# A change to a kernel

A Trainium2 kernel in raw Bass. Each change is traced through the code before it is run; then its result is given, and at the end why.

## The inputs

From the reference program:

~~~python
kernel_name = 'mk_conv_seq_d2_conv_nhwc128_r4_c4fa64'
~~~

The reference program's inputs, by name, type and shape:

~~~text
x: float32 [1, 64, 64, 32]
L0_conv_tm_ln_in_w: float32 [2, 32]
L0_conv_tm_ln_in_b: float32 [2, 32]
L0_conv_tm_ap_w: float32 [2, 32, 32]
L0_conv_tm_ap_b: float32 [2, 32]
L0_conv_tm_ag_w: float32 [2, 32, 32]
L0_conv_tm_ag_b: float32 [2, 32]
L0_conv_tm_bp_w: float32 [2, 32, 32]
L0_conv_tm_bp_b: float32 [2, 32]
L0_conv_tm_bg_w: float32 [2, 32, 32]
L0_conv_tm_bg_b: float32 [2, 32]
L0_conv_tm_g_w: float32 [2, 32, 32]
L0_conv_tm_g_b: float32 [2, 32]
L0_conv_tm_lnout_w: float32 [2, 32]
L0_conv_tm_lnout_b: float32 [2, 32]
L0_conv_tm_zo_w: float32 [2, 32, 32]
L0_conv_tm_zo_b: float32 [2, 32]
L0_conv_ta_ln_w: float32 [2, 32]
L0_conv_ta_ln_b: float32 [2, 32]
L0_conv_ta_q_w: float32 [2, 32, 128]
L0_conv_ta_k_w: float32 [2, 32, 128]
L0_conv_ta_v_w: float32 [2, 32, 128]
L0_conv_ta_b_w: float32 [2, 32, 4]
L0_conv_ta_g_w: float32 [2, 32, 128]
L0_conv_ta_g_b: float32 [2, 128]
L0_conv_ta_o_w: float32 [2, 128, 32]
L0_conv_ta_o_b: float32 [2, 32]
L0_conv_pt_ln_w: float32 [32]
L0_conv_pt_ln_b: float32 [32]
L0_conv_pt_1_w: float32 [32, 128]
L0_conv_pt_1_b: float32 [128]
L0_conv_pt_2_w: float32 [128, 32]
L0_conv_pt_2_b: float32 [32]
L1_conv_w1: float32 [32, 8]
L1_conv_b1: float32 [8]
L1_conv_gamma: float32 [8]
L1_conv_beta: float32 [8]
L1_conv_mean: float32 [8]
L1_conv_var: float32 [8]
L1_conv_w2: float32 [8, 200]
L1_conv_b2: float32 [200]
~~~

## The kernel

This version passes the check below. Parts that the changes do not touch are left out, as marked.

~~~python
from contextlib import ExitStack
import concourse.bass as bass
from concourse import mybir
ALU = mybir.AluOpType
ACT = mybir.ActivationFunctionType
F32 = mybir.dt.float32
F32R = mybir.dt.float32r
AX_X = mybir.AxisListType.X
N = 64
C = 32
GB = 128 // C
RB = N // GB
F = RB * N
HALF = F // 2
HB = RB // 2
H = 4
CH = C // 2
TAPS = 25
KS = 5
PAD = KS // 2
G8 = 8
PW = N + 2 * PAD
PH = RB + 2 * PAD
VEC = {}
for _s in range(2):
    for _n in ("lnin_w", "lnin_b", "lnout_w", "lnout_b"):
        VEC[f"tm{_s}_{_n}"] = len(VEC)
    for _n in ("ln_w", "ln_b", "ob"):
        VEC[f"ta{_s}_{_n}"] = len(VEC)
for _n in ("pt_w", "pt_b", "pt_b2", "fold_tm0", "fold_tm1", "fold_pt", "bn_b1", "bn_gamma", "bn_beta", "bn_mean", "bn_var",
           "tm0_gb", "tm1_gb", "ta0_gb", "ta1_gb",
           "eps5", "eps5x16", "eps3", "mask_g0", "mask_g1", "lo_z", "lo_w", "lo_q", "lo_pair", "lo_row"):
# ... lines 33 to 36 left out
CONST = ("center", "mean", "ident", "bdscale", "pair")
def build_program(nc, z_rows, z_cols, vecs, consts, selrow, tm_w, tm_rows, ta_w, ta_qk, pt_w, inv_w1, inv_w2, out):
    with ExitStack() as ctx:
        def sb(name, cols, dt=F32, parts=128):
            return ctx.enter_context(nc.sbuf_tensor(name, [parts, cols], dt))
        signals = {}
        NORMS = ("tm0_ln", "tm0_lng", "tm0_lno", "tm1_ln", "tm1_lno", "ta0_ln")
        RAISES = {"abproj": 8, "abtanh": 8, "ab": 8, "t": 4, "tB_act": 1, "tB_dve": 1, "bhi": 1, "braw": 32, "bias_hop": 16,
                  "yproj": 8, "y_act": 4, "y_dve": 4, "vproj": 8, "v_act": 4, "v_dve": 4, "gates": 8, "g_act": 8, "opened": 8, "znew": 4, "oproj": 4}
        RAISES.update({k: 16 for k in ("scores", "max", "lowered", "exp", "sum", "rinv", "probs", "ptrans", "PT", "av")})
# ... lines 47 to 54 stand in the diff
                return "tail" + name[5:], 3 * int(name[4])
            for kind in ("tm", "ta"):
                if name[:2] == kind and name[2] in "01" and name[3] == "_":
                    return kind + name[3:], int(name[2]) * RAISES.get(name[4:], 2)
            return name, 0
        def sig(name):
            name = shared(name)[0]
            if name not in signals:
                signals[name] = ctx.enter_context(nc.semaphore(name))
            return signals[name]
        def at(name, count):
            return shared(name)[1] + count
        psum = ctx.enter_context(nc.psum_tensor("psum", [128, 8 * HALF], F32))
        bank = [psum[:, i * HALF:(i + 1) * HALF] for i in range(8)]
        z0R = sb("z0R", F)
        z0T = sb("z0T", F)
# ... lines 71 to 73 left out
        tmw = sb("tmw", 2 * 768)
        taw = sb("taw", 2 * TAW)
        ptw = sb("ptw", 4 * 128 + C)
        ivw1 = sb("ivw1", 128)
        def V(name):
            return vec[:, VEC[name]:VEC[name] + 1]
        def K(name):
# ... lines 81 to 86 stand in the diff
        wyh = sb("wyh", 2 * H * 128)
        wohalf = sb("wohalf", 2 * C)
        identr = sb("identr", 128, F32R)
        bnscale = sb("bnscale", 4)
        folded = sb("folded", 3)
# ... lines 92 to 94 left out
        Y = sb("Y", H * F)
# ... lines 96 to 100 left out
        braw = sb("braw", H * N)
        bhi = sb("bhi", H * N, F32R)
        bst = sb("bst", 2 * H * N, F32R)
# ... lines 104 to 112 left out
        sq, logv, rstd, xn = [[room[:, i * F:(i + 1) * F] for room in (lnroom, Y)] for i in range(4)]
        x = sb("x", F)
        y = sb("y", F)
        gate = sb("gate", F)
        gateR = sb("gateR", F)
        th = sb("th", F)
        xg = gateR
        abth = soft[:, 4 * HALF:5 * HALF]
        tP = og[0:64, 0:2 * F]
        tB = og[:, 2 * F:3 * F]
        upd = og[:, 3 * F:4 * F]
# ... lines 124 to 126 left out
        z1R = sb("z1R", F)
        z2R = sb("z2R", F)
        z2T, z4T, z3T = z0R, z0T, z1R
        perm = [vals[:, 0:F], vals[:, F:2 * F], gate]
        arrive = [vals[:, 2 * F:3 * F], vals[:, 3 * F:4 * F], z1T]
        qk = soft[0:32, 0:2 * 2 * H * 128]
        rowraw = gate[:, 0:4 * C]
        rowhi = th[:, 0:4 * C].bitcast(F32R)
# ... lines 135 to 139 left out
        xs = abv[:, 0:(N + 2 * PAD) * PW]
# ... lines 141 to 143 left out
        NPROD = 16
        prod = [room[:, i * F:(i + 1) * F] for room in (gth, lnroom, og) for i in range(4)] + [y, z1T, z1R, z2R]
        kbuf = [gate, th]
# ... lines 147 to 150 left out
        def half(buf, ch):
            return buf[:, ch * HALF:(ch + 1) * HALF]
# ... lines 153 to 155 left out
            return ap.rearrange("p (n g r) -> p n g r", n=HB, g=GB)
        xpad_v = xpad[:, :].rearrange("p (a b) -> p a b", b=PW)
        xs_v = xs.rearrange("p (a b) -> p a b", b=PW)
        def window(ch):
# ... lines 160 to 166 stand in the diff
        TILES = 16
        LAG_T, LAG_A, LAG_G = 3, 4, 5
        QUADS = 4
        EVICTED = [u for u in range(12) if u % 2 == 0]
# ... lines 171 to 176 left out
        VBANKS = ((0, 1, 4, 5), (0, 1, 4, 5))
        GBANKS = ((2, 3, 6, 7), (4, 5, 6, 7))
        OUT_BANK = 5
# ... lines 180 to 186 left out
        def av_pairs(u):
            b0 = av_banks(u)[0]
            return psum[:, b0 * HALF:(b0 + 2) * HALF].rearrange("p (a f) -> p a f", a=2)[:, :, 0:128].rearrange(
# ... lines 190 to 196 left out
        def gate_tile(u):
            m, g = tile_of(u)
            return gth[:, g * F + 4 * m * N:g * F + 4 * (m + 1) * N].rearrange("p (i a q) -> p i a q", i=2, a=2)
        def rows_of(buf, m):
            return buf[:, 4 * m * N:4 * (m + 1) * N]
# ... lines 202 to 211 left out
        def acc_of(unit):
            return SECOND_HALVES.index([(0 if unit == 1 else unit) in units for units in ACCUMULATE].index(True)) + 1
        def half_rows(ch):
            return slice(ch * HB * PW, (ch + 1) * HB * PW)
        def product_window(u):
            kind, i, g = UNITS[u]
            if kind == "B":
                return xpad_v[:, :, i:i + N]
            return xs_v[:, PAD + RB * g:PAD + RB * g + RB, i:i + N]
# ... lines 221 to 226 left out
        SECOND_BANKS = (4, 3)
# ... lines 228 to 230 left out
            return psum[:, (2 + 2 * (i % 3)) * HALF:(4 + 2 * (i % 3)) * HALF]
        WARM_START, WARM_LN, WARM_WEIGHTS = 3, 5, 2
        WARM_TRIANGLE, WARM_KERNEL = 2, 4
# ... lines 234 to 244 stand in the diff
        TAIL_QUARTERS = ((0, 2), (2, 3), (3, 4))
        TAIL_CENTRE, TAIL_VAR = ((0, 0), (2, 0), (6, 0)), ((1, 0), (2, 256), (7, 0))
        def tail_room(buf, k):
# ... lines 248 to 262 left out
        def _(sp):
            for ch in range(2):
                sp.dma_start(half(z0R, ch), z_rows[:, ch * HALF:(ch + 1) * HALF]).then_inc(sig(f"in_z0R_{ch}"), 16)
            sp.dma_start(tmw[:, 0:768], tm_w[:, 0:768]).then_inc(sig("in_tmw"), 16)
            sp.dma_start(z0T[:, :], z_cols).then_inc(sig("in_z0T"), 16)
            sp.wait_ge(sig("in_tmw"), at("in_tmw", 16))
            sp.dma_start(cst[:, 256:], consts[:, 256:]).then_inc(sig("in_const"), 16)
            sp.dma_start(tmw[:, 768:], tm_w[:, 768:]).then_inc(sig("in_tmw1"), 16)
            sp.dma_start(ptw[:, :], pt_w).then_inc(sig("in_ptw"), 16)
# ... lines 272 to 287 left out
            def attention(st, s):
# ... lines 289 to 291 left out
                for part in range(2):
                    sp.dma_start(braw[part * N:(part + 1) * N, :].rearrange("q (h k) -> q h k", h=H),
                                 bias_hop[s].rearrange("(h g) (r k) -> (g r) h k", h=H, k=N)).then_inc(sig(f"{st}_braw"), 16)
# ... lines 295 to 309 left out
        def _(pool):
# ... lines 311 to 322 left out
            def settle(i, name, dst, is_gate=False):
                pool.wait_ge(sig(f"{name}_arrived"), at(f"{name}_arrived", 16 * GB))
                src = arrive[i][:, :].rearrange("p (s r n) -> p r s n", s=GB, n=RB)
                dst = dst[:, :].rearrange("p (r s n) -> p r s n", s=GB, n=RB)
# ... lines 327 to 408 left out
        def _(act):
            def squares(name):
                src, dst, sset, cb, vb, w, eps = LN[name]
                for ch in range(2):
                    act.wait_ge(sig(f"{name}_centered"), at(f"{name}_centered", ch + 1))
                    nc.scalar.activation(half(sq[sset], ch), bank[cb[ch]][:, :], ACT.Square).then_inc(sig(f"{name}_sq"), 1)
            def log_variance(name, ch):
                src, dst, sset, cb, vb, w, eps = LN[name]
                act.wait_ge(sig(f"{name}_var"), at(f"{name}_var", ch + 1))
                nc.scalar.activation(half(logv[sset], ch), bank[vb[ch]][:, :], ACT.Ln, bias=V(eps)).then_inc(sig(f"{name}_logv"), 1)
            def inverse_deviation(name, ch):
                sset = LN[name][2]
                act.wait_ge(sig(f"{name}_logv"), at(f"{name}_logv", ch + 1))
                nc.scalar.activation(half(rstd[sset], ch), half(logv[sset], ch), ACT.Exp, scale=-0.5).then_inc(sig(f"{name}_rstd"), 1)
            def deviations(name):
                for ch in range(2):
                    log_variance(name, ch)
                    inverse_deviation(name, ch)
            def tail_squares(s, k):
                act.wait_ge(sig(f"tail{s}_centered"), at(f"tail{s}_centered", k + 1))
                nc.scalar.activation(tail_room(sq[0], k), tail_bank(TAIL_CENTRE[k], k), ACT.Square).then_inc(sig(f"tail{s}_sq"), 1)
            def tail_log(s, k):
                act.wait_ge(sig(f"tail{s}_var"), at(f"tail{s}_var", k + 1))
                nc.scalar.activation(tail_room(logv[0], k), tail_bank(TAIL_VAR[k], k), ACT.Ln, bias=V("eps5")).then_inc(sig(f"tail{s}_logv"), 1)
            def tail_exp(s, k):
                act.wait_ge(sig(f"tail{s}_logv"), at(f"tail{s}_logv", k + 1))
                nc.scalar.activation(tail_room(rstd[0], k), tail_room(logv[0], k), ACT.Exp, scale=-0.5).then_inc(sig(f"tail{s}_rstd"), 1)
            def layer_norm(name, then_tanh=True, loaded=False):
                if not loaded:
                    nc.scalar.preload_act_table_set("natural_log_exp_and_others")
                squares(name)
                deviations(name)
                if then_tanh:
                    nc.scalar.preload_act_table_set("exp_and_others")
# ... lines 443 to 445 left out
            squares("tm0_ln")
            act.wait_ge(sig("in_vec"), at("in_vec", 16))
            deviations("tm0_ln")
            nc.scalar.activation(bnscale[:, 0:1], V("bn_var"), ACT.Ln, bias=V("eps3")).then_inc(sig("bn_log"), 1)
            act.wait_ge(sig("bn_log"), at("bn_log", 1))
            nc.scalar.activation(bnscale[:, 1:2], bnscale[:, 0:1], ACT.Exp, scale=-0.5).then_inc(sig("bn_a"), 1)
            nc.scalar.preload_act_table_set("exp_and_others")
            def ab_tanh(st, hb):
                for g in range(GB):
                    u = GB * hb + g
                    act.wait_ge(sig(f"{st}_abproj"), at(f"{st}_abproj", u + 1))
                    if u >= 2:
# ... lines 458 to 479 stand in the diff
            ab_tanh("tm0", 0)
            ab_tanh("tm0", 1)
# ... lines 482 to 493 stand in the diff
            nc.scalar.preload_act_table_set("natural_log_exp_and_others")
            t_out("tm1")
            t_back("tm1")
            layer_norm("tm1_lno", False, loaded=True)
            def attention(st, s):
                if s == 0:
                    layer_norm("ta0_ln", loaded=True)
# ... lines 501 to 504 left out
                for ch in range(2):
                    for h in (0, 2):
                        act.wait_ge(sig(f"{st}_yproj"), at(f"{st}_yproj", 4 * ch + h + 1))
                        nc.scalar.activation(half(Y[:, h * F:(h + 1) * F], ch), bank[YBANKS[ch][h]],
# ... lines 509 to 513 left out
                def gate(ch, g):
                    act.wait_ge(sig(f"{st}_gates"), at(f"{st}_gates", GB * ch + g + 1))
                    nc.scalar.activation(gth[:, g * F + ch * HALF:g * F + (ch + 1) * HALF], bank[GBANKS[ch][g]], ACT.Tanh,
                                         bias=halfgb[:, 2 + s:3 + s], scale=0.5).then_inc(sig(f"{st}_g_act"), 1)
                def exponentials(t):
# ... lines 519 to 521 left out
                    nc.scalar.activation(E_[t % NE], bank[t % 4], ACT.Exp).then_inc(sig(f"{st}_exp"), 1)
# ... lines 523 to 557 left out
            def relu(n):
                act.wait_ge(sig("pt_hproj"), at("pt_hproj", n + 1))
                nc.scalar.activation(hid[n], hid_bank(n), ACT.Relu, bias=folded[:, 2:3]).then_inc(sig("pt_hact"), 1)
# ... lines 561 to 566 left out
            act.wait_ge(sig("folded"), 1)
# ... lines 568 to 577 left out
            for ch in range(2):
                act.wait_ge(sig("inv_zproj"), at("inv_zproj", ch + 1))
                nc.scalar.activation(half(zr, ch), bank[ch][:, :], ACT.Relu, bias=bnscale[:, 3:4],
                                     scale=bnscale[:, 2:3]).then_inc(sig("inv_zr"), 1)
            act.wait_ge(sig("b2shift"), at("b2shift", GB))
            for n, u in enumerate(ON_POOL):
# ... lines 584 to 586 left out
                nc.scalar.activation(kbuf[n % 2][:, :], kern_banks(u), ACT.Identity, bias=product_bias(u)).then_inc(sig("inv_kbuf"), 1)
            act.wait_ge(sig("inv_done"), 2)
            nc.scalar.activation(half(res, 1), bank[1][:, :], ACT.Copy).then_inc(sig("inv_result1"), 1)
            act.wait_ge(sig("inv_result1"), at("inv_result1", 1))
# ... lines 591 to 605 stand in the diff
                    dve.wait_ge(sig(f"{name}_xn"), at(f"{name}_xn", ch + 1))
                    nc.vector.tensor_scalar(half(dst, ch), half(xn[sset], ch), V(w + "_w"), V(w + "_b"),
                                            ALU.mult, ALU.add).then_inc(sig(f"{name}_x"), 1)
# ... lines 609 to 614 stand in the diff
            dve.wait_ge(sig("rows_hi"), at("rows_hi", 1))
            nc.vector.scalar_tensor_tensor(rows[:, :], rowhi.bitcast(F32), V("lo_row"), rowraw[:, :],
                                           ALU.mult, ALU.add).then_inc(sig("rows_ready"), 1)
            layer_norm("tm0_ln")
            def score_weights():
                for s in range(2):
                    dve.wait_ge(sig("qk_product"), at("qk_product", s + 1))
                    nc.vector.tensor_tensor(wyh[:, s * 512:(s + 1) * 512].rearrange("p (h m) -> p h m", h=H),
                                            bank[6 + s][:, :].rearrange("p (h m) -> p h m", h=H),
                                            K("bdscale").unsqueeze(1).broadcast_to([128, H, 128]), ALU.mult).then_inc(sig("wyh_ready"), 1)
            def attention_constants():
                dve.wait_ge(sig("in_const"), at("in_const", 16))
                nc.vector.tensor_copy(pairr[:, :], K("pair")).then_inc(sig("pair_ready"), 1)
                nc.vector.tensor_copy(identr[:, :], K("ident")).then_inc(sig("pair_ready"), 1)
            def other_weights():
# ... lines 630 to 632 left out
                nc.vector.tensor_reduce(stackid[:, :], K("ident").rearrange("p (j m) -> p m j", m=C), AX_X, ALU.add).then_inc(sig("stackid"), 1)
                dve.wait_ge(sig("w2_hi"), at("w2_hi", 1))
                nc.vector.scalar_tensor_tensor(w2s[:, :], w2hi.bitcast(F32), V("lo_w"), w2raw,
                                               ALU.mult, ALU.add).then_inc(sig("w2_ready"), 1)
            def attention_weights():
                dve.wait_ge(sig("in_taw"), at("in_taw", 16))
                for s in range(2):
                    nc.vector.tensor_scalar(wohalf[:, s * C:(s + 1) * C], taw[:, s * TAW + 272:s * TAW + 304], 0.5, None,
                                            ALU.mult).then_inc(sig("wo_ready"), 1)
                dve.wait_ge(sig("bn_a"), at("bn_a", 1))
                nc.vector.tensor_tensor(bnscale[:, 2:3], bnscale[:, 1:2], V("bn_gamma"), ALU.mult).then_inc(sig("bn_b"), 1)
                nc.vector.tensor_tensor(bnscale[:, 0:1], V("bn_b1"), V("bn_mean"), ALU.subtract).then_inc(sig("bn_b"), 1)
                dve.wait_ge(sig("bn_b"), at("bn_b", 2))
                nc.vector.scalar_tensor_tensor(bnscale[:, 3:4], bnscale[:, 0:1], bnscale[:, 2:3], V("bn_beta"),
                                               ALU.mult, ALU.add).then_inc(sig("bn_ready"), 1)
            def ab_product(st):
                for hb in range(2):
                    for g in range(GB):
                        u = GB * hb + g
                        dve.wait_ge(sig(f"{st}_abtanh"), at(f"{st}_abtanh", u + 1))
# ... lines 653 to 687 stand in the diff
                    nc.vector.tensor_tensor(half(znew, ch), half(upd, ch), half(zres, ch), ALU.add).then_inc(sig(f"{st}_z"), 1)
            ab_product("tm0")
            tm_rest("tm0", 0, gate, z0T, z1T, (), attention_constants)
            layer_norm("tm1_ln")
            ab_product("tm1")
            tm_rest("tm1", 1, gateR, z1R, z2R, ("z1_settled", "gate1_settled"), other_weights)
            def tail_norm(s, k):
                w = TAIL[s][1]
                dve.wait_ge(sig(f"tail{s}_rstd"), at(f"tail{s}_rstd", k + 1))
                if s == 1:
                    nc.vector.scalar_tensor_tensor(tail_room(x, k), tail_bank(TAIL_CENTRE[k], k), V(w + "_w"), tail_room(rstd[0], k),
                                                   ALU.mult, ALU.mult).then_inc(sig("tail1_x"), 1)
                    return
                nc.vector.tensor_tensor(tail_room(xn[0], k), tail_bank(TAIL_CENTRE[k], k), tail_room(rstd[0], k),
                                        ALU.mult).then_inc(sig("tail0_xn"), 1)
                dve.wait_ge(sig("tail0_xn"), at("tail0_xn", k + 1))
                nc.vector.tensor_scalar(tail_positions(x, s, k), by_positions(tail_room(xn[0], k), k), V(w + "_w"), V(w + "_b"),
                                        ALU.mult, ALU.add).then_inc(sig("tail0_x"), 1)
            def attention(st, s, zres, znew, others, part_of):
                if s == 0:
                    layer_norm("ta0_ln")
                    score_weights()
                def residual(m):
# ... lines 711 to 713 left out
                    src = bank[OUT_BANK][:, 0:256]
                    if part_of is cols_of:
                        src = src.rearrange("p (n r) -> p n r", r=4)
                    nc.vector.scalar_tensor_tensor(part_of(znew, m), src, V(f"{st}_ob"), part_of(zres, m),
                                                   ALU.add, ALU.add).then_inc(sig(f"{st}_znew"), 1)
# ... lines 719 to 723 left out
                for ch in range(2):
                    for h in (1, 3):
                        dve.wait_ge(sig(f"{st}_yproj"), at(f"{st}_yproj", 4 * ch + h + 1))
                        nc.vector.tensor_copy(half(Y[:, h * F:(h + 1) * F], ch), bank[YBANKS[ch][h]]).then_inc(sig(f"{st}_y_dve"), 1)
# ... lines 728 to 732 left out
                for again in range(2):
                    nc.vector.scalar_tensor_tensor(bst[:, :].rearrange("p (h a k) -> p h a k", h=H, a=2)[:, :, again, :],
                                                   bhi[:, :].bitcast(F32).rearrange("p (h k) -> p h k", h=H), V("lo_pair"),
                                                   braw[:, :].rearrange("p (h k) -> p h k", h=H), ALU.mult, ALU.add).then_inc(sig(f"{st}_bst"), 1)
# ... lines 737 to 768 left out
            def relu(n):
                dve.wait_ge(sig("pt_hproj"), at("pt_hproj", n + 1))
                nc.vector.tensor_scalar(hid[n], hid_bank(n), folded[:, 2:3], 0.0, ALU.add, ALU.max).then_inc(sig("pt_hdve"), 1)
            def padded_result(ch):
                dve.wait_ge(sig("xpad_zero"), at("xpad_zero", 1))
                dve.wait_ge(sig("pt_hused"), at("pt_hused", ch + 1))
                nc.vector.scalar_tensor_tensor(window(ch), rows8(bank[SECOND_BANKS[ch]][:, :]), V("pt_b2"), rows8(half(z4T, ch)),
                                               ALU.add, ALU.add).then_inc(sig("pt_z"), 1)
# ... lines 777 to 784 left out
            for ch in range(2):
                dve.wait_ge(sig("inv_zr"), at("inv_zr", ch + 1))
                nc.vector.tensor_copy(half(zhi, ch), half(zr, ch)).then_inc(sig("inv_zhi"), 1)
                dve.wait_ge(sig("inv_zhi"), at("inv_zhi", ch + 1))
                nc.vector.scalar_tensor_tensor(half(zst, ch), half(zhi, ch).bitcast(F32), V("lo_z"), half(zr, ch),
                                               ALU.mult, ALU.add).then_inc(sig("inv_zst"), 1)
            dve.wait_ge(sig("b2shift"), at("b2shift", GB))
            for u in ON_DVE:
# ... lines 793 to 800 left out
                nc.vector.scalar_tensor_tensor(rows8(prod[u % NPROD]), rows8(kern_banks(u)), product_bias(u), product_window(u),
                                               ALU.add, ALU.mult).then_inc(sig("inv_prod_dve"), 1)
            dve.wait_ge(sig("inv_done"), 1)
            nc.vector.tensor_copy(half(res, 0), bank[0][:, :]).then_inc(sig("inv_result0"), 1)
        @block.tensor
        def _(pe):
            mm = nc.tensor.matmul
            def keep_warm(b, n, operand=cst):
                for _ in range(n):
                    mm(bank[b][:, 0:256], operand[:, 0:128], operand[:, 0:256], start=True, stop=True, skip_group_check=True)
            def centre(name, waits):
                src, dst, sset, cb, vb, w, eps = LN[name]
                for ch in range(2):
                    for who, count in waits[ch]:
                        pe.wait_ge(sig(who), at(who, count))
                    mm(bank[cb[ch]], K("center"), half(src, ch), start=name not in LN_OF_SUM, stop=True,
                       skip_group_check=True).then_inc(sig(f"{name}_centered"), 1)
# ... lines 818 to 828 stand in the diff
                if warm is None:
                    warm = WARM_LN - 1 if name in LN_BIAS_FOLDED else WARM_LN
                keep_warm(0 if name.endswith("lno") else 4, warm)
            def tail_centre(s, k):
# ... lines 833 to 835 left out
                mm(by_positions(tail_bank(TAIL_CENTRE[k], k), k), K("center"), tail_positions(TAIL[s][0], s, k),
                   start=True, stop=True, skip_group_check=True).then_inc(sig(f"tail{s}_centered"), 1)
            def tail_variance(s, k):
# ... lines 839 to 841 left out
                mm(tail_bank(TAIL_VAR[k], k), K("mean"), tail_room(sq[0], k), start=True, stop=True,
                   skip_group_check=True).then_inc(sig(f"tail{s}_var"), 1)
            pe.wait_ge(sig("blank"), at("blank", 1))
            keep_warm(4, WARM_START, sq[0])
            pe.wait_ge(sig("in_stats"), at("in_stats", 16))
            layer_norm("tm0_ln", ([("in_z0R_0", 16)], [("in_z0R_1", 16)]), 0)
            def query_key_products():
                pe.wait_ge(sig("in_qk"), at("in_qk", 16))
                for s in range(2):
                    for h in range(H):
                        q0 = s * 1024 + h * 128
                        last = mm(bank[6 + s][:, h * 128:(h + 1) * 128], qk[:, q0:q0 + 128], qk[:, q0 + 512:q0 + 640], start=True, stop=True)
                    last.then_inc(sig("qk_product"), 1)
# ... lines 855 to 861 stand in the diff
                       rows[:, 2 * C * s:2 * C * s + 2 * C].unsqueeze(1).broadcast_to([128, HB, 2 * C]),
                       start=True, stop=False, skip_group_check=True)
            def ab_projections(st, s, hb):
                name = ("in_tmw", "in_tmw1")[s]
                pe.wait_ge(sig(name), at(name, 16))
                pe.wait_ge(sig(f"{st}_ln_x"), at(f"{st}_ln_x", 1 + hb))
                for r in range(HB):
                    for ch in range(2):
                        for g in range(GB):
# ... lines 871 to 884 stand in the diff
                    hf, cc = c // CH, c % CH
                    if c == CH // 2:
                        between()
                    kept = ab[64 * hf:64 * hf + 64, :].rearrange("p (m k) -> p m k", k=C)
                    moved = ab[64 * hf:64 * hf + 64, :].rearrange("p (r g k) -> p g r k", g=GB, k=C)
                    last = mm(bank[c // 8][0:64, (c % 8) * N:(c % 8 + 1) * N].rearrange("p (g r) -> p g r", g=GB),
# ... lines 891 to 897 stand in the diff
                    pe.wait_ge(sig("in_ptw"), at("in_ptw", 16))
                    pe.wait_ge(sig("in_vec"), at("in_vec", 16))
# ... lines 900 to 924 stand in the diff
            pe.wait_ge(sig("tm0_ln_x"), at("tm0_ln_x", 2))
            ab_biases("tm0", 0, 1)
            ab_projections("tm0", 0, 1)
# ... lines 928 to 937 stand in the diff
            pe.wait_ge(sig("tm1_ln_x"), at("tm1_ln_x", 2))
# ... lines 939 to 950 stand in the diff
                    layer_norm("ta0_ln", ln_waits, 0)
                    query_key_products()
                pe.wait_ge(sig("in_taw"), at("in_taw", 16))
                for ch in range(2):
# ... lines 955 to 958 left out
                    mm(bank[4 + ch][0:16, :], taw[:, w0 + 256:w0 + 272], half(x, ch), start=True, stop=True).then_inc(sig(f"{st}_bproj"), 1)
                def factors(ch):
# ... lines 961 to 963 left out
                    for h in range(H):
                        pe.wait_ge(sig("wyh_ready"), at("wyh_ready", 2 if s == 1 or h == 3 else 1))
                        mm(bank[YBANKS[ch][h]], wyh[:, s * 512 + h * 128:s * 512 + (h + 1) * 128], half(x, ch),
                           start=True, stop=True).then_inc(sig(f"{st}_yproj"), 1)
                def values(ch):
# ... lines 969 to 973 left out
                    for j in range(4):
                        for g in range(GB):
                            r = 8 * ch + 2 * j
                            last = mm(bank[VBANKS[ch][g]][:, 128 * j:128 * j + 128], x[C * g:C * g + C, r * N:(r + 2) * N], taw[C * g:C * g + C, w0:w0 + 128],
                                      start=True, stop=True, skip_group_check=True)
                            if j == 3:
                                last.then_inc(sig(f"{st}_vproj"), 1)
                def gates(ch):
                    for g in range(GB):
                        mm(bank[GBANKS[ch][g]], taw[C * g:C * g + C, w0 + 128:w0 + 256], x[C * g:C * g + C, ch * HALF:(ch + 1) * HALF],
                           start=True, stop=True, skip_group_check=True).then_inc(sig(f"{st}_gates"), 1)
                def scores(p):
                    for t in (2 * p, 2 * p + 1):
                        mm(bank[t % 4], pairr[:, :], bst[:, :], start=True, stop=False, skip_group_check=True)
                    for a in range(2):
                        for i2 in range(2):
                            for t in (2 * p, 2 * p + 1):
                                m, g = tile_of(t)
                                r = 4 * m + 2 * i2 + a
                                last = mm(bank[t % 4][64 * i2:64 * i2 + 64, :].rearrange("p (h a k) -> p h a k", h=H, a=2)[:, :, a, :],
# ... lines 994 to 996 left out
                                if a == 1 and i2 == 1:
                                    last.then_inc(sig(f"{st}_scores"), 1)
# ... lines 999 to 1016 left out
                def out_projection(m):
# ... lines 1018 to 1024 left out
                    for b in range(GB):
                        q = og[:, 1024 * m + 256 * b:1024 * m + 256 * (b + 1)]
                        last = mm(bank[OUT_BANK][C * b:C * b + C, 0:256], wohalf[:, s * C:(s + 1) * C], q,
                                  start=True, stop=True, skip_group_check=True)
                    last.then_inc(sig(f"{st}_oproj"), 1)
                for t in range(TILES + LAG_G):
                    if LAG_T <= t < TILES + LAG_T:
# ... lines 1032 to 1039 left out
                        for h in range(H):
                            last = nc.tensor.transpose(t_bank(u)[:, 128 * h:128 * h + 128],
# ... lines 1042 to 1048 left out
                    if LAG_A <= t < TILES + LAG_A:
# ... lines 1050 to 1059 left out
                        for i2 in range(2):
                            v0 = value_block(m, g, i2)
                            for a in range(2):
                                for h in range(H):
                                    last = mm(bank[av_banks(u)[a]][C * h:C * h + C, 64 * i2:64 * i2 + 64],
# ... lines 1065 to 1096 left out
            def second_layer(ch):
                pe.wait_ge(sig("pt_hact"), 2 * ch + 2)
                pe.wait_ge(sig("pt_hdve"), 2 * ch + 2)
                for g in range(GB):
                    last = mm(bank[SECOND_BANKS[ch]][C * g:C * g + C, :], ptw[:, 512:512 + C], hid[4 * ch + g], start=True, stop=True,
                              skip_group_check=True)
# ... lines 1103 to 1123 left out
            def accumulate(n, ch):
                for u in ACCUMULATE[n]:
                    wait_product(u)
                for u in ACCUMULATE[n]:
                    kind, i, g = UNITS[u]
                    if kind == "B":
                        last = mm(bank[ch], K("ident"), half(prod[u % NPROD], ch), start=n == 1, stop=False, skip_group_check=True)
                    else:
                        last = mm(bank[ch][C * g:C * g + C, :], stackid[:, :], half(prod[u % NPROD], ch), start=False, stop=n == 8,
                                  skip_group_check=True)
# ... lines 1134 to 1137 left out
            for u, (kind, i, g) in enumerate(UNITS):
# ... lines 1139 to 1143 left out
                for ch in range(2):
                    pe.wait_ge(sig("inv_zst"), ch + 1)
                    if kind == "B":
                        last = mm(half(kern_banks(u), ch), w2s[:, (KS + i) * 128:(KS + i + 1) * 128], half(zst, ch), start=True, stop=True)
                    else:
                        last = mm(half(kern_banks(u), ch), w2s[C * g:C * g + C, i * 128:(i + 1) * 128], half(zst, ch)[C * g:C * g + C, :],
# ... lines 1150 to 1153 left out
def kernel(**inputs):
# ... lines 1155 to 1194 left out
    mean = diag(np.full((C, C), 1.0 / C, f4))
# ... lines 1196 to 1239 left out
~~~

## The check

Each version is built for the chip and then run in the instruction-level simulator with its race detector on. The run must end, and the outputs must be finite and agree with the reference within bounds. A version can fail by a data race, a semaphore race, a deadlock, NaN or inf, wrong values, a read of memory that it has not written, or a refusal by the build. The simulator fills memory that was never written with NaN and refuses most reads of bytes that still belong to an earlier tile. The race detector takes semaphore waits and drains, with what follows from them, as order. Queue order serves between TensorE's matmuls and transposes, except in the row-tile case below; on another engine it does not order a compute instruction's write after an earlier compute instruction's read, whatever the distance. It also counts as data races, when nothing orders them, two engines on one PSUM bank and 32-partition quadrant, reads included; two matmuls from different row tiles of one tiling mode into one bank and quadrant; and two Pool instructions in which different Q7 cores both read or both write the same 16 partitions, the cores being counted from each operand's start partition. A wait on an engine's compute instruction covers its earlier compute instructions. Most reads of SBUF or PSUM bytes last written under another tensor's name are refused, padding included.

## Change 1, to the kernel above

~~~diff
--- before.py
+++ after.py
@@ -47,8 +47,8 @@
         RAISES.update({"avout": 6, "og_pool": 6, "og_dve": 10})
         def shared(name):
             for norm in NORMS:
-                if name == norm + "_xn":
-                    return "ln_xn", 2 * [n for n in NORMS if n not in LN_BIAS_FOLDED].index(norm)
+                if name in (norm + "_xn", norm + "_x"):
+                    return "ln_" + name[len(norm) + 1:], 2 * [n for n in NORMS if n not in LN_BIAS_FOLDED].index(norm)
                 if name.startswith(norm + "_"):
                     return "ln_" + name[len(norm) + 1:], 2 * NORMS.index(norm)
             if name[:4] == "tail" and name[5] == "_":
@@ -81,6 +81,9 @@
             i = CONST.index(name)
             return cst[:, 128 * i:128 * i + 128]
         halfgb = sb("halfgb", 4)
+        neggb = sb("neggb", 1)
+        wz = sb("wz", 2 * 128)
+        zoc = sb("zoc", 2 * 128)
         selr = sb("selr", 128, F32R)
         rows = sb("rows", 2 * 2 * C, F32R)
         pairr = sb("pairr", 128, F32R)
@@ -160,7 +163,7 @@
             return xpad_v[:, HB * ch:HB * ch + HB, PAD:PAD + N]
         def rows8(ap):
             return ap.rearrange("p (a b) -> p a b", b=N)
-        AB_BANKS = ((4, 5, 6, 7), (0, 1, 2, 3))
+        AB_BANKS = (((4, 5, 6, 7), (0, 1, 2, 3)), ((6, 7, 0, 2), (4, 5, 1, 3)))
         T_ORDER = (0, 2, 1, 3)
         def unit_parts(b):
             return bank[b].rearrange("p (r a k) -> p r a k", a=2, k=C)
@@ -234,11 +237,12 @@
         LN = {
             "tm0_ln": (z0R, x, 0, (0, 1), (2, 3), "tm0_lnin", "eps5"),
             "tm0_lng": (z0T, xg, 1, (4, 5), (6, 7), "tm0_lnin", "eps5"),
-            "tm0_lno": (tB, y, 0, (2, 3), (6, 7), "tm0_lnout", "eps5x16"),
-            "tm1_ln": (upd, x, 0, (0, 1), (2, 3), "tm1_lnin", "eps5"),
-            "tm1_lno": (tB, y, 0, (2, 3), (6, 7), "tm1_lnout", "eps5x16"),
-            "ta0_ln": (upd, x, 0, (0, 1), (2, 3), "ta0_ln", "eps5"),
+            "tm0_lno": (tB, None, 0, (1, 3), (1, 3), None, "eps5x16"),
+            "tm1_ln": (upd, x, 0, (4, 5), (1, 3), "tm1_lnin", "eps5"),
+            "tm1_lno": (tB, None, 0, (1, 3), (1, 3), None, "eps5x16"),
+            "ta0_ln": (upd, x, 0, (0, 2), (1, 3), "ta0_ln", "eps5"),
         }
+        GATE_BANKS = (0, 2)
         LN_OF_SUM = ("tm1_ln", "ta0_ln")
         LN_BIAS_FOLDED = ("tm0_lno", "tm1_lno")
         TAIL = ((z3T, "ta1_ln", True), (z4T, "pt", False))
@@ -458,22 +462,28 @@
                         act.wait_ge(sig(f"{st}_ab"), at(f"{st}_ab", u - 1))
                     nc.scalar.activation(
                         abth[:, (u % 2) * 256:(u % 2) * 256 + 256].rearrange("p (r k) -> p r k", k=C),
-                        unit_parts(AB_BANKS[hb][g])[:, :, 1, :], ACT.Tanh, scale=0.5).then_inc(sig(f"{st}_abtanh"), 1)
+                        unit_parts(AB_BANKS[int(st[2])][hb][g])[:, :, 1, :], ACT.Tanh, scale=0.5).then_inc(sig(f"{st}_abtanh"), 1)
             def gate_tanh(st, s, chs=(0, 1)):
                 for ch in chs:
                     act.wait_ge(sig(f"{st}_gproj"), at(f"{st}_gproj", ch + 1))
                     act.wait_ge(sig("halfgb"), at("halfgb", 1))
-                    nc.scalar.activation(half(th, ch), bank[4 + ch], ACT.Tanh, bias=halfgb[:, s:s + 1],
+                    nc.scalar.activation(half(th, ch), bank[6 + ch], ACT.Tanh, bias=halfgb[:, s:s + 1],
                                          scale=0.5).then_inc(sig(f"{st}_gtanh"), 1)
             def t_out(st):
                 for b in (0, 1):
                     if st == "tm0" and b == 1:
                         log_variance("tm0_lng", 0)
                         log_variance("tm0_lng", 1)
+                        inverse_deviation("tm0_lng", 0)
+                        inverse_deviation("tm0_lng", 1)
                     act.wait_ge(sig(f"{st}_t"), at(f"{st}_t", T_ORDER.index(b) + 1))
-                    nc.scalar.activation(tP[:, :].rearrange("m (n g c) -> m c g n", g=GB, c=C)[:, 8 * b:8 * b + 8],
-                                         bank[b][0:64, :].rearrange("m (c g n) -> m c g n", c=8, g=GB),
+                    nc.scalar.activation(tP[:, :].rearrange("m (n g c) -> m n g c", g=GB, c=C)[:, :, :, 8 * b:8 * b + 8],
+                                         bank[b][0:64, :].rearrange("m (c g n) -> m n g c", c=8, g=GB),
                                          ACT.Copy).then_inc(sig(f"{st}_tP_act"), 1)
+            def gate_exponential(ch):
+                act.wait_ge(sig("tm0_gproj"), at("tm0_gproj", ch + 1))
+                act.wait_ge(sig("neggb"), 1)
+                nc.scalar.activation(half(th, ch), bank[GATE_BANKS[ch]], ACT.Exp, bias=neggb[:, 0:1], scale=-1.0).then_inc(sig("tm0_gexp"), 1)
             def t_back(st):
                 act.wait_ge(sig(f"{st}_ttr"), at(f"{st}_ttr", 1))
                 nc.scalar.activation(sorted_cols(half(tB, 0)), raw_cols(bank[6][:, :]), ACT.Copy).then_inc(sig(f"{st}_tB_act"), 1)
@@ -482,12 +492,15 @@
             nc.scalar.preload_act_table_set("natural_log_exp_and_others")
             squares("tm0_lng")
             t_out("tm0")
-            for ch in range(2):
-                inverse_deviation("tm0_lng", ch)
             t_back("tm0")
-            layer_norm("tm0_lno", loaded=True)
-            gate_tanh("tm0", 0)
-            layer_norm("tm1_ln")
+            gate_exponential(0)
+            squares("tm0_lno")
+            log_variance("tm0_lno", 0)
+            inverse_deviation("tm0_lno", 0)
+            gate_exponential(1)
+            log_variance("tm0_lno", 1)
+            inverse_deviation("tm0_lno", 1)
+            layer_norm("tm1_ln", loaded=True)
             ab_tanh("tm1", 0)
             ab_tanh("tm1", 1)
             gate_tanh("tm1", 1)
@@ -591,15 +604,9 @@
             act.dma_start(out[:, HALF:], half(res, 1)).then_inc(sig("stored"), 16)
         @block.vector
         def _(dve):
-            def layer_norm(name):
+            def layer_norm(name, chs=(0, 1)):
                 src, dst, sset, cb, vb, w, eps = LN[name]
-                if name in LN_BIAS_FOLDED:
-                    for ch in range(2):
-                        dve.wait_ge(sig(f"{name}_rstd"), at(f"{name}_rstd", ch + 1))
-                        nc.vector.scalar_tensor_tensor(half(dst, ch), bank[cb[ch]], V(w + "_w"), half(rstd[sset], ch),
-                                                       ALU.mult, ALU.mult).then_inc(sig(f"{name}_x"), 1)
-                    return
-                for ch in range(2):
+                for ch in chs:
                     dve.wait_ge(sig(f"{name}_rstd"), at(f"{name}_rstd", ch + 1))
                     nc.vector.tensor_tensor(half(xn[sset], ch), bank[cb[ch]][:, :], half(rstd[sset], ch),
                                             ALU.mult).then_inc(sig(f"{name}_xn"), 1)
@@ -609,6 +616,7 @@
             nc.vector.memset(sq[0][:, 0:256], 0.0).then_inc(sig("blank"), 1)
             dve.wait_ge(sig("in_vec"), at("in_vec", 16))
             nc.vector.tensor_scalar(halfgb[:, :], vec[:, VEC["tm0_gb"]:VEC["tm0_gb"] + 4], 0.5, None, ALU.mult).then_inc(sig("halfgb"), 1)
+            nc.vector.tensor_scalar(neggb[:, :], V("tm0_gb"), -1.0, None, ALU.mult).then_inc(sig("neggb"), 1)
             dve.wait_ge(sig("in_rows"), at("in_rows", 96))
             nc.vector.tensor_copy(selr[:, :], selraw[:, :]).then_inc(sig("rows_ready"), 1)
             nc.vector.tensor_copy(rowhi[:, :], rowraw[:, :]).then_inc(sig("rows_hi"), 1)
@@ -653,35 +661,52 @@
                         nc.vector.scalar_tensor_tensor(
                             ab[:, :].rearrange("p (r g k) -> p r g k", g=GB, k=C)[:, HB * hb:HB * hb + HB, g, :],
                             abth[:, (u % 2) * 256:(u % 2) * 256 + 256].rearrange("p (r k) -> p r k", k=C), 1.0,
-                            unit_parts(AB_BANKS[hb][g])[:, :, 0, :], ALU.add, ALU.mult).then_inc(sig(f"{st}_ab"), 1)
+                            unit_parts(AB_BANKS[int(st[2])][hb][g])[:, :, 0, :], ALU.add, ALU.mult).then_inc(sig(f"{st}_ab"), 1)
+            def scaled_projection(s):
+                name = ("in_tmw", "in_tmw1")[s]
+                dve.wait_ge(sig(name), at(name, 16))
+                nc.vector.tensor_scalar(wz[:, 128 * s:128 * s + 128], tmw[:, s * 768 + 640:s * 768 + 768], V(f"tm{s}_lnout_w"), None,
+                                        ALU.mult).then_inc(sig("wz"), 1)
+            def opened_gate(ch):
+                dve.wait_ge(sig("tm0_gexp"), at("tm0_gexp", ch + 1))
+                nc.vector.tensor_scalar(half(gate, ch), half(th, ch), 1.0, 3.0e38, ALU.add, ALU.min).then_inc(sig("gate_sum"), 1)
+                dve.wait_ge(sig("gate_sum"), ch + 1)
+                nc.vector.reciprocal(half(gate, ch), half(gate, ch)).then_inc(sig("tm0_gate"), 1)
             def tm_rest(st, s, g, zres, znew, others, weights):
+                if st == "tm0":
+                    scaled_projection(0)
                 for b in (2, 3):
                     dve.wait_ge(sig(f"{st}_t"), at(f"{st}_t", T_ORDER.index(b) + 1))
-                    nc.vector.tensor_copy(tP[:, :].rearrange("m (n g c) -> m c g n", g=GB, c=C)[:, 8 * b:8 * b + 8],
-                                          bank[b][0:64, :].rearrange("m (c g n) -> m c g n", c=8, g=GB)).then_inc(sig(f"{st}_tP_dve"), 1)
+                    nc.vector.tensor_copy(tP[:, :].rearrange("m (n g c) -> m n g c", g=GB, c=C)[:, :, :, 8 * b:8 * b + 8],
+                                          bank[b][0:64, :].rearrange("m (c g n) -> m n g c", c=8, g=GB)).then_inc(sig(f"{st}_tP_dve"), 1)
+                    if st == "tm0" and b == 2:
+                        scaled_projection(1)
                 if st == "tm0":
                     dve.wait_ge(sig("bias_products"), 1)
                     nc.vector.tensor_tensor(folded[:, :], bank[7][:, 0:3], vec[:, VEC["fold_tm0"]:VEC["fold_tm0"] + 3],
                                             ALU.add).then_inc(sig("folded"), 1)
+                    nc.vector.tensor_copy(zoc[:, :], bank[7][:, 128:384]).then_inc(sig("folded"), 1)
+                    layer_norm("tm0_lng", (0,))
                 dve.wait_ge(sig(f"{st}_ttr"), at(f"{st}_ttr", 2))
                 nc.vector.tensor_copy(sorted_cols(half(tB, 1)), raw_cols(bank[7][:, :])).then_inc(sig(f"{st}_tB_dve"), 1)
                 if st == "tm0":
-                    layer_norm("tm0_lng")
+                    layer_norm("tm0_lng", (1,))
                 weights()
-                layer_norm(f"{st}_lno")
-                if st == "tm0":
-                    for ch in range(2):
-                        dve.wait_ge(sig("tm0_gtanh"), at("tm0_gtanh", ch + 1))
-                        nc.vector.tensor_scalar(half(gate, ch), half(th, ch), 0.5, 0.5, ALU.mult, ALU.add).then_inc(sig("tm0_gate"), 1)
-                    dve.wait_ge(sig("tm0_gate"), 2)
-                dve.wait_ge(sig("folded"), 1)
+                dve.wait_ge(sig("folded"), 2)
                 for name in others:
                     dve.wait_ge(sig(name), at(name, 1))
                 if st == "tm0":
                     dve.wait_ge(sig("in_z0T"), at("in_z0T", 16))
                 for ch in range(2):
+                    if st == "tm0":
+                        opened_gate(ch)
                     dve.wait_ge(sig(f"{st}_zo"), at(f"{st}_zo", ch + 1))
-                    nc.vector.scalar_tensor_tensor(half(upd, ch), bank[6 + ch][:, :], folded[:, s:s + 1], half(g, ch),
+                    dve.wait_ge(sig(f"{st}_lno_rstd"), at(f"{st}_lno_rstd", ch + 1))
+                    nc.vector.tensor_tensor(half(y, ch), bank[6 + ch], half(rstd[0], ch), ALU.mult).then_inc(sig(f"{st}_zn"), 1)
+                    dve.wait_ge(sig(f"{st}_zn"), at(f"{st}_zn", ch + 1))
+                    if st == "tm0":
+                        dve.wait_ge(sig("tm0_gate"), ch + 1)
+                    nc.vector.scalar_tensor_tensor(half(upd, ch), half(y, ch), folded[:, s:s + 1], half(g, ch),
                                                    ALU.add, ALU.mult).then_inc(sig(f"{st}_upd"), 1)
                 for ch in range(2):
                     dve.wait_ge(sig(f"{st}_upd"), at(f"{st}_upd", ch + 1))
@@ -818,11 +843,12 @@
             def centre_residual(name, residual):
                 for ch in range(2):
                     mm(bank[LN[name][3][ch]], K("center"), half(residual, ch), start=True, stop=False, skip_group_check=True)
-            def variance(name):
+            def variance(name, chs=(0, 1)):
                 src, dst, sset, cb, vb, w, eps = LN[name]
-                for ch in range(2):
+                for ch in chs:
                     pe.wait_ge(sig(f"{name}_sq"), at(f"{name}_sq", ch + 1))
-                    mm(bank[vb[ch]], K("mean"), half(sq[sset], ch), start=True, stop=True).then_inc(sig(f"{name}_var"), 1)
+                    mm(bank[vb[ch]], K("mean"), half(sq[sset], ch), start=True, stop=True,
+                       skip_group_check=True).then_inc(sig(f"{name}_var"), 1)
             def layer_norm(name, waits, warm=None):
                 centre(name, waits)
                 variance(name)
@@ -855,7 +881,7 @@
             def ab_biases(st, s, hb):
                 pe.wait_ge(sig("rows_ready"), at("rows_ready", 2))
                 for g in range(GB):
-                    b = AB_BANKS[hb][g]
+                    b = AB_BANKS[s][hb][g]
                     if s == 1 and hb == 0 and g == GB - 1:
                         keep_warm(b, WARM_WEIGHTS)
                     mm(bank[b].rearrange("p (r k) -> p r k", k=2 * C), selr[:, :],
@@ -871,14 +897,14 @@
                             r0 = (HB * hb + r) * N
                             w0 = s * 768 + g * 128
                             w = tmw[C * g:C * g + C, w0:w0 + 128].rearrange("p (a h k) -> p a h k", h=2, k=C)[:, :, ch, :]
-                            last = mm(bank[AB_BANKS[hb][g]][N * ch:N * ch + N, 2 * C * r:2 * C * r + 2 * C].rearrange("p (a k) -> p a k", k=C),
+                            last = mm(bank[AB_BANKS[s][hb][g]][N * ch:N * ch + N, 2 * C * r:2 * C * r + 2 * C].rearrange("p (a k) -> p a k", k=C),
                                       x[C * g:C * g + C, r0:r0 + N], w, start=False, stop=True, skip_group_check=True)
                             if r == HB - 1 and ch == 1:
                                 last.then_inc(sig(f"{st}_abproj"), 1)
             def gate_projection(st, s, src, src_name, b0, chs=(0, 1)):
                 for ch in chs:
                     pe.wait_ge(sig(src_name), at(src_name, ch + 1))
-                    mm(bank[b0 + ch], tmw[:, s * 768 + 512:s * 768 + 640], half(src, ch), start=True, stop=True).then_inc(sig(f"{st}_gproj"), 1)
+                    mm(bank[b0[ch]], tmw[:, s * 768 + 512:s * 768 + 640], half(src, ch), start=True, stop=True).then_inc(sig(f"{st}_gproj"), 1)
             def triangle(st, lhs_kind, between):
                 pe.wait_ge(sig(f"{st}_ab"), at(f"{st}_ab", 8))
                 for c in [hf * CH + cc for cc in range(CH) for hf in range(2)]:
@@ -891,7 +917,7 @@
                               kept[:, :, lhs_kind * CH + cc], moved[:, :, :, (1 - lhs_kind) * CH + cc], start=True, stop=True)
                     if c % 8 == 7:
                         last.then_inc(sig(f"{st}_t"), 1)
-            def triangle_back(st, s, in_gap):
+            def triangle_back(st, s):
                 if st == "tm0":
                     pe.wait_ge(sig("tm0_lng_logv"), at("tm0_lng_logv", 2))
                     pe.wait_ge(sig("in_tmw1"), at("in_tmw1", 16))
@@ -900,25 +926,39 @@
                     for tm in range(2):
                         mm(bank[7][:, tm:tm + 1], tmw[:, tm * 768 + 640:tm * 768 + 768], V(f"tm{tm}_lnout_b"), start=True, stop=True,
                            skip_group_check=True)
-                    mm(bank[7][:, 2:3], ptw[0:C, 0:128], V("pt_b")[0:C, :], start=True, stop=True,
+                    mm(bank[7][:, 2:3], ptw[0:C, 0:128], V("pt_b")[0:C, :], start=True, stop=True, skip_group_check=True)
+                    pe.wait_ge(sig("wz"), 2)
+                    mm(bank[7][:, 128:384], K("center"), wz[:, :], start=True, stop=True,
                        skip_group_check=True).then_inc(sig("bias_products"), 1)
                     keep_warm(6, 1)
                 else:
-                    keep_warm(6, WARM_TRIANGLE)
+                    pe.wait_ge(sig("z1_settled"), at("z1_settled", 1))
+                    pe.wait_ge(sig("tm1_tP_act"), at("tm1_tP_act", 1))
+                    pe.wait_ge(sig("tm1_tP_dve"), at("tm1_tP_dve", 1))
+                    centre_residual("ta0_ln", z1R)
                 pe.wait_ge(sig(f"{st}_tP_act"), at(f"{st}_tP_act", 2))
                 pe.wait_ge(sig(f"{st}_tP_dve"), at(f"{st}_tP_dve", 2))
                 for n in range(RB):
                     if n == HB:
-                        pe.wait_ge(sig("folded"), 1)
+                        pe.wait_ge(sig("folded"), 2)
                     last = nc.tensor.transpose(bank[6 + n // HB][:, (n % HB) * N:(n % HB + 1) * N],
                                                tP[:, n * 128:(n + 1) * 128], K("ident")[0:64, 0:64])
                     if n % HB == HB - 1:
                         last.then_inc(sig(f"{st}_ttr"), 1)
-                layer_norm(f"{st}_lno", ([(f"{st}_tB_act", 1)], [(f"{st}_tB_dve", 1)]), 1)
-                in_gap()
-                for ch in range(2):
-                    pe.wait_ge(sig(f"{st}_lno_x"), at(f"{st}_lno_x", ch + 1))
-                    mm(bank[6 + ch][:, :], tmw[:, s * 768 + 640:s * 768 + 768], half(y, ch), start=True, stop=True).then_inc(sig(f"{st}_zo"), 1)
+                def centred_projection(ch):
+                    if st == "tm0" and ch == 1:
+                        gate_projection("tm0", 0, xg, "tm0_lng_x", GATE_BANKS, (1,))
+                    variance(f"{st}_lno", (ch,))
+                    if ch == 0:
+                        pe.wait_ge(sig(f"{st}_tB_act"), at(f"{st}_tB_act", 1))
+                    else:
+                        pe.wait_ge(sig(f"{st}_tB_dve"), at(f"{st}_tB_dve", 1))
+                    mm(bank[6 + ch][:, :], zoc[:, 128 * s:128 * s + 128], half(tB, ch), start=True, stop=True).then_inc(sig(f"{st}_zo"), 1)
+                if st == "tm0":
+                    gate_projection("tm0", 0, xg, "tm0_lng_x", GATE_BANKS, (0,))
+                centre(f"{st}_lno", ([(f"{st}_tB_act", 1)], [(f"{st}_tB_dve", 1)]))
+                centred_projection(0)
+                centred_projection(1)
             keep_warm(4, WARM_WEIGHTS)
             ab_biases("tm0", 0, 0)
             ab_projections("tm0", 0, 0)
@@ -928,10 +968,7 @@
             centre("tm0_lng", ([("in_z0T", 16), ("tm0_ab", 2)], []))
             pe.wait_ge(sig("in_const"), at("in_const", 16))
             triangle("tm0", 0, lambda: variance("tm0_lng"))
-            def in_first_gap():
-                gate_projection("tm0", 0, xg, "tm0_lng_x", 4)
-                centre_residual("tm1_ln", z0T)
-            triangle_back("tm0", 0, in_first_gap)
+            triangle_back("tm0", 0)
             layer_norm("tm1_ln", ([("tm0_upd", 1)], [("tm0_upd", 2)]), 0)
             ab_biases("tm1", 1, 0)
             ab_projections("tm1", 1, 0)
@@ -939,12 +976,9 @@
             ab_biases("tm1", 1, 1)
             ab_projections("tm1", 1, 1)
             pe.wait_ge(sig("tm1_ab"), at("tm1_ab", 2))
-            gate_projection("tm1", 1, x, "tm1_ln_x", 4)
+            gate_projection("tm1", 1, x, "tm1_ln_x", (6, 7))
             triangle("tm1", 1, lambda: None)
-            def in_gap():
-                pe.wait_ge(sig("z1_settled"), at("z1_settled", 1))
-                centre_residual("ta0_ln", z1R)
-            triangle_back("tm1", 1, in_gap)
+            triangle_back("tm1", 1)
             def attention(st, s, swap, ln_waits):
                 w0 = s * TAW
                 if s == 0:
~~~

### Trace

1. Hunks in order.
 - `shared`: `_x` of a norm joins `_xn` in the offset that skips `LN_BIAS_FOLDED`.
 - New SBUF: `neggb`, `wz`, `zoc`.
 - `AB_BANKS` is indexed by stage. tm1 uses (6,7,0,2) and (4,5,1,3).
 - `LN`: lno moves to banks (1,3)/(1,3), tm1_ln to (4,5)/(1,3), ta0_ln to (0,2)/(1,3). `GATE_BANKS` = (0,2).
 - ACT: tm1 `gate_tanh` reads banks 6,7. `gate_exponential` is new. The calls `gate_tanh("tm0", 0)` and `layer_norm("tm0_lno")` go. The tP copies loop in another order.
 - DVE: lno's normalisation goes. `scaled_projection`, `opened_gate`, the `zoc` copy and the `zn` product come in. `folded` rises twice.
 - PE: `wz` is centred into bank 7. Gate projections move. `centre_residual("tm1_ln", z0T)` goes, and the ta0 one moves earlier. The projection uses `zoc` on `tB`.

2. Semaphore `ln_x`. The indices without lno are tm0_ln 0, tm0_lng 1, tm1_ln 2, ta0_ln 3, so the offsets are 0, 2, 4, 6. Each of these norms raises two, and the folded norms no longer raise `_x`. The counts fit.

3. Does tm1_ln lose its residual? `centre` uses `start=name not in LN_OF_SUM`, so tm1_ln runs with start False on banks 4,5. Those banks last held `centre("tm0_lng")`, which is center·z0T with start True. Gate projections now go to 0,2, the triangle uses 0-3, and transposes use 6,7. `keep_warm(6, 1)` stays off 4,5. The PSUM page of the Trainium skill says a matmul without `first_mm` adds where the bit is set, and the earlier start set it. The sum is center·(z0T+upd), as wanted. DVE's `xn` reads of 4,5 precede `tm0_upd`. Closed.

4. Is the folded projection algebraically right? `wz` = w⊙W and `zoc` = center^T·wz, so zoc^T·tB = W^T diag(w) center tB, multiplied afterwards by rstd. rstd is constant within a 32-row group. The weight's block structure is in left-out lines, but a grouped channel projection implies it. The bias stays in `folded`. The values hold.

5. Bank 7 in tm0. PE waits `tm0_lng_logv` 2, writes columns 0-2 and 128-383, then raises `bias_products`. DVE reads twice and raises `folded` to 2. PE waits 2 before transpose n=8 enters bank 7. `wz` reaches 2 after DVE's b=2 copy, which needs only `tm0_t` 2, already issued. No cycle here.

6. Banks 0,2,1,3 after tm0's triangle. PE waits `tP_act` 2 (ACT read 0,1) and `tP_dve` 2 (DVE read 2,3) before gate ch0 and lno centring. Variance ch0 overwrites bank 1 after `lno_sq` 1, ch1 overwrites bank 3 after `lno_sq` 2. The projection enters bank 6 after `tB_act` and bank 7 after `tB_dve`. Closed.

7. tm0 waits across engines. PE gate ch0 needs lng `_x` 1. DVE produces it before its `ttr` 2 wait, from rstd that ACT issues before `t_out` b=1. ACT's `gate_exponential(0)` needs gproj 1, its squares need both centrings, and those need tB on both halves. `gate_exponential(1)` needs gproj 2, which PE issues before variance ch1. DVE then takes gexp 1, zo 1, rstd 1. No cycle.

8. tm1 banks. Unit banks 6,7 were read by `tm0_zn` before `upd`; 0,2 by the exponentials, which `upd` follows through the gate. Banks 4,5 and 1,3 are rewritten after `tm1_ln_x` 2. The tm1 gate takes 6,7 after `tm1_ab` 2. ta0's residual takes bank 0 after `tm1_tP_act` 1 and bank 2 after `tm1_tP_dve` 1. Closed.

9. Gate operands. `neggb` is written on DVE and waited by ACT. exp(-(x+b))+1, clamped at 3e38 and inverted, is the sigmoid. The in-place reciprocal waits `gate_sum`. The `natural_log_exp_and_others` set has exp. Fine.

10. Shared semaphores of the removed call. `tm0_gtanh` and `tm1_gtanh` both map through `return kind + name[3:], int(name[2]) * RAISES.get(name[4:], 2)`. The printed RAISES entries hold no `gtanh`, so the name is `tm_gtanh` with offset 0 for tm0 and 2 for tm1. Formerly tm0 raised it to 2 and tm1 to 4. After the change the only call is `gate_tanh("tm1", 1)`, so it ends at 2. A tm1 consumer that waits `at("tm1_gtanh", 1)` asks for 3.

11. Is there such a consumer? The tm1 tanh is written to `th`. The gate settles as `gate1_settled`, for which DVE waits before using `gateR`. So some instruction carries `th` on towards `gateR`. It is not in the printed DVE code, and ACT's tm1 sequence does no such copy. It belongs in the left-out Pool part, whose wait line is not printed. In the earlier version an adequate wait on this semaphore had to be 3 or 4, since 1 and 2 were met by tm0. The diff leaves that part unchanged. The alternative is a wait on a later ACT signal such as `tm1_tP_act`, which would be odd for a gate sent out early.

12. The consequence. With `tm_gtanh` stopped at 2, the mover of the gate waits for 3, `gate1_settled` never rises, and DVE stops before tm1's `upd`. PE then stops at ta0_ln's centring. Had every gtanh count been renumbered, the diff would show it, in `shared` as it does for `_x` or in `RAISES`; it does not.

13. Weighing. Banks, the reused residual and the algebra hold; the riskiest of them, accumulation onto banks 4,5, is closed by `GATE_BANKS` and the bank table. The one open disagreement is `tm_gtanh`: 2 increments against an offset of 2 in `shared`. The exact wait line is unseen, but data flow from `th` to `gateR` calls for it. A hang in the second triangle stage is forecast.

Verdict before the run: it deadlocks (chance of passing: 22 in 100).

### Result

The version deadlocked.

~~~text
DeadlockException: Deadlock detected!
simulate(): machine quiescent with 33 timeline(s) still parked — deadlock:
  core 0 I-156: parked on SemWait { wait: SyncWait { sync_type: semaphore, id: 138, ant_name: Some("tm_gtanh"), wait_mode: sem_ge_imm, wait_value: Some(4), wait_reg: None }, receive_overhead_ns: 35 }
  core 0 I-1887: parked on SemWait { wait: SyncWait { sync_type: semaphore, id: 139, ant_name: Some("z1_settled"), wait_mode: sem_ge_imm, wait_value: Some(1), wait_reg: None }, receive_overhead_ns: 12 }
[cut]
~~~

## Trying a fix

Steps 10 to 12 found this fault: I-156 waits for 4 on `tm_gtanh`, which is offset 2 plus both halves, while only tm1's 2 increments remain. The repair makes that offset 0; an entry in `RAISES` renumbers every user. The other parked timelines are cut.

~~~diff
--- before.py
+++ after.py
@@ -45,5 +45,5 @@
                   "yproj": 8, "y_act": 4, "y_dve": 4, "vproj": 8, "v_act": 4, "v_dve": 4, "gates": 8, "g_act": 8, "opened": 8, "znew": 4, "oproj": 4}
         RAISES.update({k: 16 for k in ("scores", "max", "lowered", "exp", "sum", "rinv", "probs", "ptrans", "PT", "av")})
-        RAISES.update({"avout": 6, "og_pool": 6, "og_dve": 10})
+        RAISES.update({"avout": 6, "og_pool": 6, "og_dve": 10, "gtanh": 0})
         def shared(name):
             for norm in NORMS:
~~~

With `gtanh` at 0, `at("tm1_gtanh", 2)` is 2, the number that `gate_tanh("tm1", 1)` raises, so I-156 can go on and `z1_settled` should follow. No allocation or other count moves. The remaining risk lies beyond the old stop: ta0_ln now centres in banks 0 and 2, and left-out attention lines could touch bank 2 before its second half is read. The printed waits elsewhere agree, so passing is likely. Chance of passing: 83 in 100.

The patched version passed the check.

The run confirms the offset repair: with `"gtanh": 0` the tm1 waits are met and the version runs to its end without a race, though it was not run on a chip. The patch cures the fault, adds no wait and gives up no part of the change. The line of I-156's wait is left out; that its count goes through `at` was inferred from 4 being 2 plus 2, and the pass bears it out, since a literal 4 would not have been met. Of the other parked timelines the message does print one, I-1887 on `z1_settled`. The forecast's worry over bank 2 was a guess at left-out attention lines; the run did not bear it out. `shared` could equally map the name itself.

## Why change 1 failed

The rule comes from the code: in `shared`, the offset `int(name[2]) * RAISES.get(name[4:], 2)` stands for increments that the earlier stage makes, and a name without an entry in `RAISES` is taken to be raised twice per stage. Before the change, `gate_tanh("tm0", 0)` made those two increments. A chip would be harmed too: the debugging page of the Trainium skill counts an unsatisfiable semaphore wait among the causes of a kernel hang.

The trace in hindsight. The forecast of a deadlock was right, and step 10 decided it. Step 11 inferred the consumer from the flow from `th` to `gateR`, since its wait line is left out; the message confirms that a wait on this semaphore exists. Step 12 has "the mover of the gate waits for 3"; the parked value is 4, that is 2 plus a count of 2. Step 12 also names `gate1_settled` as what never rises, while the printed part of the message names `z1_settled`. Change 1 moved PE's wait for that from `in_gap` to an earlier place in `triangle_back`, ahead of all its tm1 tP waits. So "PE then stops at ta0_ln's centring" is placed too late: PE stops before `centre_residual` and the tm1 transposes. DVE then stops at its wait for `tm1_ttr`, which stands before its waits for the settled signals, so it does not get as far as the wait for `gate1_settled` on which step 12 has it stop. The patched version passed, so the banks, the reused residual and the algebra that step 13 weighed as sound brought no second failure.

To carry over. When a change alters how often one stage raises a semaphore that several stages share through a computed offset, recount the increments against the waits of that stage and the shifted waits of the later ones.
